# A change to a kernel

A Trainium2 kernel in raw Bass. Each change is traced through the code before it is run; then its result is given, and at the end why.

## The inputs

From the reference program:

~~~python
kernel_name = 'mk_conv_seq_d2_conv_nchw128_r2_e094ff'
~~~

The reference program's inputs, by name, type and shape:

~~~text
x: float32 [32, 64, 56, 56]
L0_conv_w1: float32 [64, 64, 3, 3]
L0_conv_gamma1: float32 [64]
L0_conv_beta1: float32 [64]
L0_conv_w2: float32 [64, 64, 3, 3]
L0_conv_gamma2: float32 [64]
L0_conv_beta2: float32 [64]
L1_conv_a: float32 [64]
L1_conv_b: float32 [64]
L1_conv_alpha_table: float32 [32, 8]
L1_conv_mix: float32 [64, 8]
L1_conv_id_gain: float32 [64]
L1_conv_bias: float32 [64]
~~~

## The kernel

This version passes the check below. Parts that the changes do not touch are left out, as marked.

~~~python
from contextlib import ExitStack
import concourse.bass as bass
from concourse import mybir
F32 = mybir.dt.float32
F16 = mybir.dt.float16
BF16 = mybir.dt.bfloat16
I32 = mybir.dt.int32
U16 = mybir.dt.uint16
ALU = mybir.AluOpType
ACT = mybir.ActivationFunctionType
AX = mybir.AxisListType
N, C, H, W = 32, 64, 56, 56
P = 2 * C
PAIRS = N // 2
PX = H * W
HP, WP = H + 2, W + 2
TAPS = 9
ROWS = 7
TILE = ROWS * W
TILES = 4
BANDS = 2
BAND = H // BANDS
EARLY_TILES = 2
EARLY_ROWS = ((0, 15), (27, 43))
LATE_ROWS = ((15, 27), (43, H))
HB = BAND + 2
COUNTS = 2 * TILES
BANK = 512
EPS = 1e-5
SPLIT = 64.0
K = 32
R = 8
CHUNK = PX // 2
CHUNKS = 2 * PAIRS
SUB = CHUNK // 4
QUADS = 4
TABLES = 5
STEPS = 16
CENTRES = STEPS + 1
T_ABS, T_CUBE, T_SQ, T_LIN, T_VAL = range(TABLES)
SIGN_QUADS = (1, 2, 3)
VECTOR_QUADS = (0,)
GROUP = 32
BUFS = 4
COPIES = 256
SHIFT = 192.0
POINT = 2.0 ** 25
TOP = 33 * POINT - 128
WIDEN = 256.0
GAMMA1, BETA1, GAMMA2, BETA2, SP_A, SP_B, ID_GAIN, BIAS, N_PAR = range(9)
(BN1_S, BN1_B, BN2_S, BN2_B, U_S, U_B, U_FLOOR, U_LO, U_HI, NEG_B2, AMP, INV_AMP, CELL_B,
 N_CST) = range(14)
def wait_past(eng, sem, count):
    if not isinstance(count, int) or count > 0:
        eng.wait_ge(sem, count)
# ... lines 56 to 60 left out
def convolutions(nc, sem, keep, wts, par_dram, mix_t, alpha_t, x, y1, y2):
    with ExitStack() as ctx:
        def sb(name, shape, dt=F32):
            return ctx.enter_context(nc.sbuf_tensor(name, shape, dt))
        xin = [sb(f"xin{b}", [P, PX]) for b in range(2)]
        split = [[sb(f"split{b}{part}", [P, HP * WP], F16) for part in range(2)] for b in range(2)]
        band_split = [[sb(f"band_split{b}{part}", [P, 2 * HB * WP], F16) for part in range(2)] for b in range(2)]
        halo = [sb(f"halo{b}", [P, 2 * W]) for b in range(2)]
        yout = [sb(f"yout{b}", [P, PX]) for b in range(2)]
        stats = sb("stats", [P, PAIRS * COUNTS, 6])
        mv = sb("mv", [P, 2])
        mean2 = sb("mean2", [P, 2])
        tmp = sb("tmp", [P, 8])
        raw = [sb(f"w_raw{n}", [P, TAPS * C]) for n in range(2)]
        below = [sb(f"w_below{n}", [P, TAPS * C]) for n in range(2)]
# ... lines 76 to 92 left out
        dhi = sb("dhi", [P, 2, TABLES, QUADS])
        dlo = sb("dlo", [P, 2, TABLES, QUADS])
        acc = ctx.enter_context(nc.psum_tensor("acc", [P, 2 * TILES, BANK], F32))
        ps_small = acc[:, 2 * TILES - 1, TILE:BANK]
        par, cst, avg, thr = keep["par"], keep["cst"], keep["avg"], keep["thr"]
        w_loaded = [sem(f"w_loaded{n}") for n in range(2)]
        small_loaded = sem("small_loaded")
# ... lines 100 to 103 left out
        early_hi = sem("early_hi_done")
        early_lo = sem("early_lo_done")
        halo_hi = sem("halo_hi_done")
        halo_lo = sem("halo_lo_done")
        w_chain = sem("w_chain")
        w_ready = sem("first_weights_ready")
        second_weights_ready = sem("second_weights_ready")
# ... lines 111 to 114 left out
        tile_begun = sem("tile_begun")
        steps_ready = sem("steps_ready")
        chain = sem("table_chain")
        borders_clear = sem("borders_clear")
        band_borders_clear = sem("band_borders_clear")
        normed = sem("normed")
        hi_done = sem("hi_done")
        lo_done = sem("lo_done")
        tile_done = sem("tile_done")
        evacuated = sem("evacuated")
        counted = sem("counted")
        tail = sem("bn_chain")
        stats_ready = sem("stats_ready")
        mean_ready = sem("mean_ready")
        var_ready = sem("var_ready")
        root_ready = sem("root_ready")
        bn_ready = sem("bn_ready")
        spline_ready = sem("spline_constants_ready")
# ... lines 133 to 135 left out
        def inner(t, first, end):
            return t[:, :].rearrange("p (h w) -> p h w", h=HP)[:, 1 + first:1 + end, 1:W + 1]
        def rows(t, first, end):
            return t[:, :].rearrange("p (h w) -> p h w", h=H)[:, first:end, :]
        def pieces(g, conv):
            if isinstance(g, int) and g == 0:
                return [(True, first, end) for first, end in EARLY_ROWS] + [(False, first, end) for first, end in LATE_ROWS]
            return [(False, 0, H)]
        def late(g):
            return g + 2
        def lo_late(g, conv):
            return g + 2 if conv == 0 else PAIRS + 1 + 2 * (g - PAIRS + 1)
        def bands(t):
            return t[:, :].rearrange("p (r h w) -> p r h w", r=2, h=HB)
        def band_inner(t):
            return bands(t)[:, :, 1:1 + BAND, 1:W + 1]
        def halo_row(t, band):
            own = slice(band * C, (band + 1) * C)
            row = HB - 1 if band == 0 else 0
            return bands(t)[own, :, row, 1:W + 1]
        def halo_of(t, band):
            return t[band * C:(band + 1) * C, :].rearrange("p (r w) -> p r w", r=2)
# ... lines 158 to 163 left out
        def is_last(n):
            return n in (half_rounds - 1, 2 * half_rounds - 1)
        @block.sync
        def _(sp):
            for first, end in EARLY_ROWS:
                sp.dma_start(xin[0][:, first * W:end * W], x[0][:, first * W:end * W]).then_inc(early_loaded, 16)
            for half in range(2):
                sp.dma_start(raw[0][half * C:(half + 1) * C, :], wts[0]).then_inc(w_loaded[0], 16)
            for first, end in LATE_ROWS:
                sp.dma_start(xin[0][:, first * W:end * W], x[0][:, first * W:end * W]).then_inc(late_loaded, 16)
            sp.dma_start(xin[1][:, :], x[1]).then_inc(loaded[1], 16)
            for half in range(2):
                sp.dma_start(raw[1][half * C:(half + 1) * C, :], wts[1]).then_inc(w_loaded[1], 16)
                sp.dma_start(par[half * C:(half + 1) * C, :], par_dram).then_inc(small_loaded, 16)
                sp.dma_start(mix_sb[:, half * C:(half + 1) * C], mix_t).then_inc(small_loaded, 16)
# ... lines 179 to 224 left out
        def _(pool):
            done = [0]
            def link(ins):
                done[0] += 1
                ins.then_inc(pool_chain, 1)
                pool.wait_ge(pool_chain, done[0])
            link(pool.memset(avg[:, :], 0.0))
            for base in (0, -C, C):
                link(pool.affine_select(out=avg[:, :], in_=avg[:, :], compare_op=ALU.not_equal, fill=0.5,
                                        base=base, pattern=[[-1, P]], channel_multiplier=1))
            pool.memset(tmp[:, 7:8], 0.0).then_inc(averaging_ready, 1)
            link(pool.memset(ident4[:, :], 0.0))
            for g in range(4):
                link(pool.affine_select(out=ident4[:, :], in_=ident4[:, :], compare_op=ALU.not_equal, fill=1.0,
                                        base=-g * GROUP, pattern=[[-1, GROUP]], channel_multiplier=1))
            link(pool.memset(cst[:, CELL_B:CELL_B + 1], SHIFT - 0.5 + 2.0 ** -10))
            for q in range(QUADS):
                for g in range(4):
                    above = SHIFT + 1 + 2 * (4 * q + g)
                    link(pool.memset(thr[g * GROUP:(g + 1) * GROUP, q:q + 1],
                                     0.5 - above if q in SIGN_QUADS else above))
                    link(pool.memset(keep["above"][g * GROUP:(g + 1) * GROUP, q:q + 1], above))
            pool.wait_ge(w_loaded[1], 32)
            link(pool.tensor_scalar(below[1][:, :], raw[1][:, :], 0.0, None, ALU.is_lt))
            link(pool.tensor_scalar(signs[1][:, :], raw[1][:, :], 0.0, None, ALU.is_gt))
            link(pool.tensor_tensor(signs[1][:, :], signs[1][:, :], below[1][:, :], ALU.subtract))
            pool.wait_ge(w_chain, 2)
            for part in range(2):
                pool.tensor_scalar(keep["w"][1][part][:, :], signs[1][:, :], row_scale[:, part:part + 1],
                                   None, ALU.mult).then_inc(second_weights_ready, 1)
            pool.wait_ge(steps_ready, 1)
            for t in range(TABLES):
                for half in range(2):
                    for q in range(QUADS):
                        for part, d in enumerate((dhi, dlo)):
                            link(pool.tensor_scalar(keep["diag"][part][:, half, t, q, :], ident4[:, :],
                                                    d[:, half, t, q:q + 1], None, ALU.mult))
        @block.scalar
        def _(act):
            def hi_parts(g, b, i, conv):
                if not (isinstance(g, int) and g < 2):
                    act.wait_ge(tile_done, TILES * (g - 1))
                if conv == 1:
                    act.wait_ge(loaded[b], 16 * (half_rounds - 1 + b) + 48 * (i - half_rounds + 1))
                    normed_so_far = 2 * (g - PAIRS)
                    for t in (xin[b], halo[b]):
                        act.activation(t[:, :], t[:, :], ACT.Relu, bias=cst[:, BN1_B:BN1_B + 1],
                                       scale=cst[:, BN1_S:BN1_S + 1]).then_inc(normed, 1)
                    act.wait_ge(normed, normed_so_far + 2)
                    for band in range(BANDS):
                        act.activation(halo_row(band_split[b][0], band), halo_of(halo[b], band),
                                       ACT.Identity, scale=1.0 / SPLIT).then_inc(halo_hi, 1)
                    act.activation(band_inner(band_split[b][0]),
                                   xin[b][:, :].rearrange("p (r h w) -> p r h w", r=2, h=BAND),
                                   ACT.Identity, scale=1.0 / SPLIT).then_inc(hi_done, 1)
                    return
                for early, first, end in pieces(g, conv):
                    if early:
                        act.wait_ge(early_loaded, 32)
                    elif isinstance(g, int) and g == 0:
                        act.wait_ge(late_loaded, 32)
                    else:
                        act.wait_ge(loaded[b], 16 * i + 16 * b)
                    act.activation(inner(split[b][0], first, end), rows(xin[b], first, end),
                                   ACT.Identity, scale=1.0 / SPLIT).then_inc(early_hi if early else hi_done, 1)
            def evacuate(g, b, i, conv):
                wait_past(act, stored[b], 16 * i)
                wait_past(act, counted, COUNTS * (g - 1))
                for part in range(2):
                    act.wait_ge(tile_done, TILES * g + 2 * part + 2)
                    act.activation(yout[b][:, :].rearrange("p (r k x) -> p k r x", r=2, k=TILES)[:, 2 * part:2 * part + 2],
                                   acc[:, 4 * part:4 * part + 4, 0:TILE].rearrange("p (k r) x -> p k r x", r=2),
                                   ACT.Copy).then_inc(evacuated, 1)
            def convolve(conv):
                start = conv * half_rounds
                hi_parts(2 * start, 0, start, conv)
                def body(i, n):
                    hi_parts(2 * i + 1, 1, i, conv)
                    evacuate(2 * i, 0, i, conv)
                    if not is_last(n):
                        hi_parts(2 * i + 2, 0, i + 1, conv)
                    evacuate(2 * i + 1, 1, i, conv)
                rounds(act, conv, body)
                act.wait_ge(var_ready, conv + 1)
                act.activation(tmp[:, 2:3], tmp[:, 1:2], ACT.Sqrt).then_inc(root_ready, 1)
                act.wait_ge(bn_ready, conv + 1)
                if conv == 1:
                    act.wait_ge(spline_ready, 2)
            act.wait_ge(w_chain, 1)
            act.activation(tmp[:, 5:6], row_scale[:, 0:1], ACT.Identity)
            convolve(0)
            convolve(1)
        @block.vector
        def _(dve):
            count = {w_chain: 0, chain: 0, tail: 0}
            def link(ins, of):
                count[of] += 1
                ins.then_inc(of, 1)
                dve.wait_ge(of, count[of])
            for part, scale in enumerate((SPLIT, 1.0)):
                link(dve.memset(row_scale[:, part:part + 1], scale), w_chain)
            for t in (*split[0], *split[1]):
                image = t[:, :].rearrange("p (h w) -> p h w", h=HP)
                dve.memset(image[:, 0:HP:HP - 1, :], 0.0).then_inc(borders_clear, 1)
                dve.memset(image[:, 1:H + 1, 0:WP:WP - 1], 0.0).then_inc(borders_clear, 1)
            def clear_bands():
                for t in (*band_split[0], *band_split[1]):
                    for r in range(2):
                        image = bands(t)[:, r]
                        dve.memset(image[0:C, 0:1, 1:W + 1], 0.0).then_inc(band_borders_clear, 1)
                        dve.memset(image[C:P, HB - 1:HB, 1:W + 1], 0.0).then_inc(band_borders_clear, 1)
                        dve.memset(image[:, :, 0:WP:WP - 1], 0.0).then_inc(band_borders_clear, 1)
            dve.wait_ge(w_loaded[0], 32)
            link(dve.tensor_scalar(below[0][:, :], raw[0][:, :], 0.0, None, ALU.is_lt), w_chain)
            link(dve.scalar_tensor_tensor(out=signs[0][:, :], in0=raw[0][:, :], scalar=0.0, in1=below[0][:, :],
# ... lines 340 to 343 left out
            def lo_parts(g, b, conv):
                if conv == 1:
                    for band in range(BANDS):
                        dve.wait_ge(halo_hi, 2 * (g - PAIRS) + band + 1)
                        dve.scalar_tensor_tensor(out=halo_row(band_split[b][1], band),
                                                 in0=halo_row(band_split[b][0], band), scalar=-SPLIT,
                                                 in1=halo_of(halo[b], band), op0=ALU.mult,
                                                 op1=ALU.add).then_inc(halo_lo, 1)
                    dve.wait_ge(hi_done, late(g))
                    for r in range(2):
                        image = xin[b][:, r * CHUNK:(r + 1) * CHUNK].rearrange("p (h w) -> p h w", h=BAND)
                        dve.scalar_tensor_tensor(out=band_inner(band_split[b][1])[:, r],
                                                 in0=band_inner(band_split[b][0])[:, r], scalar=-SPLIT, in1=image,
                                                 op0=ALU.mult, op1=ALU.add).then_inc(lo_done, 1)
                    return
                for early, first, end in pieces(g, conv):
                    if early:
                        dve.wait_ge(early_hi, 1 + EARLY_ROWS.index((first, end)))
                    elif (first, end) in LATE_ROWS:
                        dve.wait_ge(hi_done, late(g) - 1 + LATE_ROWS.index((first, end)))
                    else:
                        dve.wait_ge(hi_done, late(g))
                    dve.scalar_tensor_tensor(out=inner(split[b][1], first, end), in0=inner(split[b][0], first, end),
                                             scalar=-SPLIT, in1=rows(xin[b], first, end), op0=ALU.mult,
                                             op1=ALU.add).then_inc(early_lo if early else lo_done, 1)
            def take_stats(g, b, base):
                for t in range(COUNTS):
                    part, r, k = t // 4, t // 2 % 2, t // 4 * 2 + t % 2
                    dve.wait_ge(evacuated, 2 * g + 1 + part)
                    own = slice((r * TILES + k) * TILE, (r * TILES + k + 1) * TILE)
                    dve.bn_stats(stats[:, bass.ds(COUNTS * (g - base) + t, 1), :], yout[b][:, own]).then_inc(counted, 1)
            def copy_table():
                dve.wait_ge(table_ready, 1)
                dve.tensor_copy(ctl[:, :, 2:K + 2],
                                ps_small[:, 0:3 * K].rearrange("p (l k) -> p l k", l=3)).then_inc(table_copied, 1)
            def normalised_tables():
                def col(c):
                    return cst[:, c:c + 1]
# ... lines 382 to 421 left out
                link(dve.tensor_tensor(keep["first"][:, :], keep["plain"][:, :], halves[:, :], ALU.add), chain)
# ... lines 423 to 431 left out
                def col(c):
                    return cst[:, c:c + 1]
# ... lines 434 to 444 left out
            def spline_constants():
                def col(c):
                    return cst[:, c:c + 1]
                t = tmp[:, 6:7]
                dve.wait_ge(bn_ready, 2)
                link(dve.tensor_scalar(col(NEG_B2), col(BN2_B), -1.0, None, ALU.mult), tail)
                link(dve.tensor_tensor(t, col(U_S), col(BN2_B), ALU.mult), tail)
                link(dve.tensor_tensor(col(U_B), t, col(U_FLOOR), ALU.add), tail)
                link(dve.tensor_tensor(t, par[:, ID_GAIN:ID_GAIN + 1], col(BN2_B), ALU.mult), tail)
                link(dve.tensor_tensor(t, t, par[:, BIAS:BIAS + 1], ALU.add), tail)
                link(dve.tensor_tensor(t, t, col(INV_AMP), ALU.mult), tail)
                for name in ("first", "plain"):
                    first = keep[name][:, T_VAL:T_VAL + 1]
                    dve.tensor_tensor(first, first, t, ALU.add).then_inc(spline_ready, 1)
                dve.wait_ge(spline_ready, 2)
            def norm(conv, s, gamma):
                dve.wait_ge(counted, (conv + 1) * PAIRS * COUNTS)
                dve.bn_aggr(mv[:, :], stats[:, :, :]).then_inc(stats_ready, 1)
                dve.wait_ge(mean_ready, conv + 1)
                link(dve.tensor_copy(mean2[:, :], ps_small[:, 96:98]), tail)
                link(dve.tensor_tensor(tmp[:, 0:1], mv[:, 0:1], mean2[:, 0:1], ALU.subtract), tail)
                link(dve.tensor_tensor(tmp[:, 0:1], tmp[:, 0:1], tmp[:, 0:1], ALU.mult), tail)
                link(dve.tensor_scalar(tmp[:, 0:1], tmp[:, 0:1], EPS, None, ALU.add), tail)
                dve.tensor_tensor(tmp[:, 1:2], tmp[:, 0:1], mean2[:, 1:2], ALU.add).then_inc(var_ready, 1)
                dve.wait_ge(root_ready, conv + 1)
                root, r, t = tmp[:, 2:3], tmp[:, 3:4], tmp[:, 4:5]
                link(dve.reciprocal(r, root), tail)
                link(dve.tensor_tensor(t, r, r, ALU.mult), tail)
                link(dve.tensor_tensor(t, t, tmp[:, 1:2], ALU.mult), tail)
                link(dve.tensor_scalar(t, t, -0.5, 1.5, ALU.mult, ALU.add), tail)
                link(dve.tensor_tensor(r, r, t, ALU.mult), tail)
                scale, bias = cst[:, s:s + 1], cst[:, s + 1:s + 2]
                link(dve.tensor_tensor(scale, r, par[:, gamma:gamma + 1], ALU.mult), tail)
                link(dve.tensor_tensor(t, mean2[:, 0:1], scale, ALU.mult), tail)
                dve.tensor_tensor(bias, par[:, gamma + 1:gamma + 2], t, ALU.subtract).then_inc(bn_ready, 1)
            for conv, (s, gamma) in enumerate(((BN1_S, GAMMA1), (BN2_S, GAMMA2))):
                base = conv * PAIRS
                lo_parts(base, 0, conv)
                def body(i, n):
                    lo_parts(2 * i + 1, 1, conv)
                    take_stats(2 * i, 0, base)
                    if n == half_rounds:
                        steps()
                    if n == 0:
                        copy_table()
                        normalised_tables()
                        clear_bands()
                    if not is_last(n):
                        lo_parts(2 * i + 2, 0, conv)
                    take_stats(2 * i + 1, 1, base)
                    if n == 0:
                        coefficients()
                    if n == half_rounds:
                        position_constants()
# ... lines 499 to 502 left out
        def _(pe):
            def spline_tables():
                pe.wait_ge(small_loaded, 13 * 16)
                pe.wait_ge(evacuated, 2)
                for l, mix in enumerate((mix_sb[:, :], mix_by_group[:, 0, :], mix_by_group[:, 1, :])):
                    mm = pe.matmul(ps_small[:, l * K:(l + 1) * K], mix, alpha_sb[:, :], start=True, stop=True)
                mm.then_inc(table_ready, 1)
            def conv_pair(g, b, weights, conv):
                apart = len(pieces(g, conv)) > 1
                if apart:
                    pe.wait_ge(early_lo, 2)
                else:
                    if conv == 1:
                        pe.wait_ge(halo_lo, 2 * (g - PAIRS) + 2)
                    pe.wait_ge(lo_done, lo_late(g, conv))
                with_tables = isinstance(g, int) and g == 1
                for k in range(TILES):
                    if apart and k == EARLY_TILES:
                        pe.wait_ge(lo_done, lo_late(g, conv))
                    if with_tables and k == 1:
                        spline_tables()
                    if with_tables and k == TILES - 1:
                        pe.wait_ge(table_copied, 1)
                    wait_past(pe, evacuated, 2 * (g - 1) + 1 + (k >= 2))
                    pe.sem_inc(tile_begun, 1)
                    for tap in range(TAPS):
                        dy, dx = divmod(tap, 3)
                        for part in range(2):
                            for r in range(2):
                                own = slice(r * C, (r + 1) * C)
                                for h in range(2):
                                    if conv == 0:
                                        first = h * BAND + k * ROWS + dy
                                        image = split[b][part][:, :].rearrange("p (h w) -> p h w", h=HP)
                                    else:
                                        first = k * ROWS + dy
                                        image = bands(band_split[b][part])[:, h]
                                    mm = pe.matmul(acc[h * C:(h + 1) * C, 2 * k + r, 0:TILE],
                                                   weights[part][own, tap * C:(tap + 1) * C],
                                                   image[own, first:first + ROWS, dx:dx + W],
                                                   start=(tap == 0 and part == 0),
                                                   stop=(tap == TAPS - 1 and part == 1))
                    mm.then_inc(tile_done, 1)
            pe.wait_ge(w_ready, 2)
            pe.wait_ge(borders_clear, 8)
            for conv in range(2):
                def body(i, n):
                    for b in range(2):
                        conv_pair(2 * i + b, b, keep["w"][conv], conv)
                rounds(pe, conv, body)
                pe.wait_ge(stats_ready, conv + 1)
                if conv == 0:
                    pe.wait_ge(band_borders_clear, 24)
                    pe.wait_ge(averaging_ready, 1)
                    pe.wait_ge(second_weights_ready, 2)
                pe.matmul(ps_small[:, 96:98], avg[:, :], mv[:, :], start=True, stop=True).then_inc(mean_ready, 1)
def spline(nc, sem, keep, y2, x, out):
    with ExitStack() as ctx:
        def sb(name, shape, dt=F32):
            return ctx.enter_context(nc.sbuf_tensor(name, shape, dt))
# ... lines 563 to 569 left out
        tab = [ctx.enter_context(nc.psum_tensor(f"tab{s}", [P, 4, BANK], F32)) for s in range(2)]
        cst, par, thr, first = keep["cst"], keep["par"], keep["thr"], keep["first"]
# ... lines 572 to 612 left out
        def _(sp):
            def part(t, i, b):
                return in_front(sp, t[2 * i + b // 2][:, (b % 2) * CHUNK:(b % 2 + 1) * CHUNK])
            def load(i, b):
                c = BUFS * i + b
                ysrc = part(y2, i, b)
                xsrc = part(x, i, b)
                before, free = in_front(sp, c - 1), in_front(sp, 16 * (i + b // BUFS))
                wait_past(sp, offset_ready, before)
                wait_past(sp, cell_ready, before)
                sp.dma_start(place[b % 2][:, :], ysrc).then_inc(y_loaded[b % 2], 16)
                wait_past(sp, stored[b % BUFS], free)
                sp.dma_start(lin[b % BUFS][:, :], xsrc).then_inc(x_loaded[b % BUFS], 16)
            def spread(i, b):
                c = BUFS * i + b
                made, used = in_front(sp, c + 1), in_front(sp, vector_masks(c - 2))
                used_signs = in_front(sp, sign_masks(c - 2))
                sp.wait_ge(cell_ready, made)
                wait_past(sp, mask_ready, used)
                wait_past(sp, sign_mask_ready, used_signs)
                first_two = isinstance(c, int) and c < 2
                for g in range(2 if first_two else 4):
                    for j in range(4):
                        sp.dma_start(cell4[b % 2][g * GROUP:(g + 1) * GROUP, j, :],
                                     cell[b % 2][j * GROUP:(j + 1) * GROUP, :]).then_inc(copied[b % 2], 16)
            def store(i, b):
                dst = part(out, i, b)
                made = in_front(sp, BUFS * i + b + 1)
                sp.wait_ge(whole, made)
                sp.dma_start(dst, lin[b % BUFS][:, :]).then_inc(stored[b % BUFS], 16)
            spread(0, 0)
            load(0, 2)
            spread(0, 1)
            def body(i, b, n):
                if exists(n, b - 1):
                    store(i, b - 1)
                if exists(n, b + 3):
                    load(i, b + 3)
                if exists(n, b + 2):
                    spread(i, b + 2)
            rounds(sp, body)
            store(CHUNKS // BUFS - 1, BUFS - 1)
            for b in range(BUFS):
                sp.wait_ge(stored[b], 16 * (CHUNKS // BUFS))
        @block.scalar
        def _(act):
            def position(i, b):
                act.wait_ge(sum_ready, BUFS * i + b + 1)
                act.activation(place[b % 2][:, :], lin[b % BUFS][:, :], ACT.Identity, bias=cc(U_B),
                               scale=cc(U_S)).then_inc(place_ready, 1)
            def cells(i, b):
                act.wait_ge(fixed_ready, BUFS * i + b + 1)
                wait_past(act, copied[b % 2], 256 * (2 * i + b // 2))
                upper = place[b % 2][:, :].bitcast(U16)[:, 1:2 * CHUNK:2]
                act.activation(cell[b % 2][:, :], upper, ACT.Identity, bias=cc(CELL_B),
                               scale=2.0 ** -9).then_inc(cell_ready, 1)
            def spread(i, b):
                act.wait_ge(cell_ready, BUFS * i + b + 1)
                for g in range(2, 4):
                    for j in range(4):
                        act.dma_start(cell4[b % 2][g * GROUP:(g + 1) * GROUP, j, :],
                                      cell[b % 2][j * GROUP:(j + 1) * GROUP, :]).then_inc(copied[b % 2], 16)
            def sides(i, b):
                c = BUFS * i + b
                act.wait_ge(offset_ready, c + 1)
                wait_past(act, cubes_ready, c)
                act.activation(side[:, :], offset[b % 2][:, :], ACT.Abs, scale=1 / POINT).then_inc(side_ready, 1)
            def sign_mask(i, b, q):
                act.wait_ge(copied[b % 2], 256 * (2 * i + b // 2 + 1))
                wait_past(act, table_ready, TABLES * (BUFS * i + b - 1))
                act.activation(mask[b % 2][q][:, :, :], cell4[b % 2][:, :, :], ACT.Sign,
                               bias=thr[:, q:q + 1]).then_inc(sign_mask_ready, 1)
            position(0, 0)
            cells(0, 0)
            spread(0, 0)
            position(0, 1)
            cells(0, 1)
            spread(0, 1)
            sides(0, 0)
            def body(i, b, n):
                following, after = exists(n, b + 1), exists(n, b + 2)
                if after:
                    position(i, b + 2)
                if following:
                    sign_mask(i, b + 1, SIGN_QUADS[0])
                if after:
                    cells(i, b + 2)
                if following:
                    sign_mask(i, b + 1, SIGN_QUADS[1])
                    sign_mask(i, b + 1, SIGN_QUADS[2])
                    sides(i, b + 1)
            rounds(act, body)
# ... lines 705 to 806 left out
        def _(pe):
            def table(i, b, t):
                c = BUFS * i + b
                wait_past(pe, table_used, TABLES * c + t - 1)
                for q in range(QUADS):
                    if t == 0 and isinstance(c, int) and c == 0:
                        pe.wait_ge(mask_ready, q + 1)
                    elif t == 0 and q in SIGN_QUADS:
                        pe.wait_ge(sign_mask_ready, sign_masks(c - 1) + SIGN_QUADS.index(q) + 1)
                    elif t == 0:
                        pe.wait_ge(mask_ready, vector_masks(c - 1) + VECTOR_QUADS.index(q) + 1)
                    for sub in range(4):
                        for part in range(2):
                            for j in range(4):
                                mm = pe.matmul(tab[(b + t) % 2][j * GROUP:(j + 1) * GROUP, sub, 0:SUB],
                                               keep["diag"][part][:, j % 2, t, q, :],
                                               mask[b % 2][q][:, j, sub * SUB:(sub + 1) * SUB],
                                               start=(q == 0 and part == 0),
                                               stop=(q == QUADS - 1 and part == 1))
                mm.then_inc(table_ready, 1)
            def body(i, b, n):
                for t in range(TABLES):
                    table(i, b, t)
            for i in range(CHUNKS // BUFS):
                for b in range(BUFS):
                    body(i, b, i)
def build(nc, x, w1, w2, par_dram, mix_t, alpha_t, out):
    y1 = nc.dram_tensor("y1_scratch", (PAIRS, P, PX), F32).ap()
    y2 = nc.dram_tensor("y2_scratch", (PAIRS, P, PX), F32).ap()
    x_pairs = x.rearrange("(j a) c h w -> j (a c) (h w)", a=2)
    out_pairs = out.rearrange("(j a) c h w -> j (a c) (h w)", a=2)
    with ExitStack() as ctx:
        def sb(name, shape, dt=F32):
            return ctx.enter_context(nc.sbuf_tensor(name, shape, dt))
        def sem(name):
            return ctx.enter_context(nc.semaphore(name))
        keep = {
            "par": sb("par_sb", [P, N_PAR]),
            "cst": sb("cst", [P, N_CST]),
            "avg": sb("avg", [P, P]),
            "thr": sb("thr", [P, QUADS]),
            "first": sb("first", [P, TABLES]),
# ... lines 849 to 859 left out
def kernel(x, L0_conv_w1, L0_conv_gamma1, L0_conv_beta1, L0_conv_w2, L0_conv_gamma2, L0_conv_beta2,
# ... lines 861 to 874 left out
    args = [nc.dram_tensor("in_" + name, a.shape, F32, kind="ExternalInput").ap() for name, a in arrays.items()]
    out = nc.dram_tensor("out", (N, C, H, W), F32, kind="ExternalOutput").ap()
# ... lines 877 to 880 left out
~~~

## The check

Each version is built for the chip and then run in the instruction-level simulator with its race detector on. The run must end, and the outputs must be finite and agree with the reference within bounds. A version can fail by a data race, a semaphore race, a deadlock, NaN or inf, wrong values, a read of memory that it has not written, or a refusal by the build. The simulator fills memory that was never written with NaN and refuses most reads of bytes that still belong to an earlier tile. The race detector takes semaphore waits and drains, with what follows from them, as order. Queue order serves between TensorE's matmuls and transposes, except in the row-tile case below; on another engine it does not order a compute instruction's write after an earlier compute instruction's read, whatever the distance. It also counts as data races, when nothing orders them, two engines on one PSUM bank and 32-partition quadrant, reads included; two matmuls from different row tiles of one tiling mode into one bank and quadrant; and two Pool instructions in which different Q7 cores both read or both write the same 16 partitions, the cores being counted from each operand's start partition. A wait on an engine's compute instruction covers its earlier compute instructions. Most reads of SBUF or PSUM bytes last written under another tensor's name are refused, padding included.

## Change 1, to the kernel above

~~~diff
--- before.py
+++ after.py
@@ -23,6 +23,7 @@
 EARLY_TILES = 2
 EARLY_ROWS = ((0, 15), (27, 43))
 LATE_ROWS = ((15, 27), (43, H))
+BAND_PIECES = ((0, 15), (15, BAND))
 HB = BAND + 2
 COUNTS = 2 * TILES
 BANK = 512
@@ -69,6 +70,10 @@
         yout = [sb(f"yout{b}", [P, PX]) for b in range(2)]
         stats = sb("stats", [P, PAIRS * COUNTS, 6])
         mv = sb("mv", [P, 2])
+        most = sb("mean_var_of_most", [P, 2])
+        most_scaled = sb("scaled_mean_var_of_most", [P, 2])
+        rest = sb("mean_var_of_rest", [P, 2])
+        apart2 = sb("between", [P, 2])
         mean2 = sb("mean2", [P, 2])
         tmp = sb("tmp", [P, 8])
         raw = [sb(f"w_raw{n}", [P, TAPS * C]) for n in range(2)]
@@ -118,6 +123,8 @@
         borders_clear = sem("borders_clear")
         band_borders_clear = sem("band_borders_clear")
         normed = sem("normed")
+        band_early_hi = sem("early_band_hi_done")
+        band_early_lo = sem("early_band_lo_done")
         hi_done = sem("hi_done")
         lo_done = sem("lo_done")
         tile_done = sem("tile_done")
@@ -141,6 +148,8 @@
             if isinstance(g, int) and g == 0:
                 return [(True, first, end) for first, end in EARLY_ROWS] + [(False, first, end) for first, end in LATE_ROWS]
             return [(False, 0, H)]
+        def split_up(g, conv):
+            return isinstance(g, int) and g == conv * PAIRS
         def late(g):
             return g + 2
         def lo_late(g, conv):
@@ -167,8 +176,6 @@
         def _(sp):
             for first, end in EARLY_ROWS:
                 sp.dma_start(xin[0][:, first * W:end * W], x[0][:, first * W:end * W]).then_inc(early_loaded, 16)
-            for half in range(2):
-                sp.dma_start(raw[0][half * C:(half + 1) * C, :], wts[0]).then_inc(w_loaded[0], 16)
             for first, end in LATE_ROWS:
                 sp.dma_start(xin[0][:, first * W:end * W], x[0][:, first * W:end * W]).then_inc(late_loaded, 16)
             sp.dma_start(xin[1][:, :], x[1]).then_inc(loaded[1], 16)
@@ -244,6 +251,17 @@
                     link(pool.memset(thr[g * GROUP:(g + 1) * GROUP, q:q + 1],
                                      0.5 - above if q in SIGN_QUADS else above))
                     link(pool.memset(keep["above"][g * GROUP:(g + 1) * GROUP, q:q + 1], above))
+            cleared = [0]
+            def clear(region):
+                cleared[0] += 1
+                pool.memset(region, 0.0).then_inc(band_borders_clear, 1)
+                pool.wait_ge(band_borders_clear, cleared[0])
+            for t in (*band_split[0], *band_split[1]):
+                for r in range(2):
+                    image = bands(t)[:, r]
+                    clear(image[0:C, 0:1, 1:W + 1])
+                    clear(image[C:P, HB - 1:HB, 1:W + 1])
+                    clear(image[:, :, 0:WP:WP - 1])
             pool.wait_ge(w_loaded[1], 32)
             link(pool.tensor_scalar(below[1][:, :], raw[1][:, :], 0.0, None, ALU.is_lt))
             link(pool.tensor_scalar(signs[1][:, :], raw[1][:, :], 0.0, None, ALU.is_gt))
@@ -259,14 +277,33 @@
                         for part, d in enumerate((dhi, dlo)):
                             link(pool.tensor_scalar(keep["diag"][part][:, half, t, q, :], ident4[:, :],
                                                     d[:, half, t, q:q + 1], None, ALU.mult))
+        def x_bands(b, first, end):
+            return xin[b][:, :].rearrange("p (r h w) -> p r h w", r=2, h=BAND)[:, :, first:end]
+        def split_bands(b, part, first, end):
+            return band_inner(band_split[b][part])[:, :, first:end]
         @block.scalar
         def _(act):
+            def first_bands(b):
+                for early, (first, end) in zip((True, False), BAND_PIECES):
+                    for t in (x_bands(b, first, end), halo[b][:, :]) if early else (x_bands(b, first, end),):
+                        act.activation(t, t, ACT.Relu, bias=cst[:, BN1_B:BN1_B + 1],
+                                       scale=cst[:, BN1_S:BN1_S + 1]).then_inc(normed, 1)
+                    act.wait_ge(normed, 2 if early else 3)
+                    if early:
+                        for band in range(BANDS):
+                            act.activation(halo_row(band_split[b][0], band), halo_of(halo[b], band),
+                                           ACT.Identity, scale=1.0 / SPLIT).then_inc(halo_hi, 1)
+                    act.activation(split_bands(b, 0, first, end), x_bands(b, first, end), ACT.Identity,
+                                   scale=1.0 / SPLIT).then_inc(band_early_hi if early else hi_done, 1)
             def hi_parts(g, b, i, conv):
                 if not (isinstance(g, int) and g < 2):
                     act.wait_ge(tile_done, TILES * (g - 1))
                 if conv == 1:
                     act.wait_ge(loaded[b], 16 * (half_rounds - 1 + b) + 48 * (i - half_rounds + 1))
-                    normed_so_far = 2 * (g - PAIRS)
+                    if split_up(g, conv):
+                        first_bands(b)
+                        return
+                    normed_so_far = 2 * (g - PAIRS) + 1
                     for t in (xin[b], halo[b]):
                         act.activation(t[:, :], t[:, :], ACT.Relu, bias=cst[:, BN1_B:BN1_B + 1],
                                        scale=cst[:, BN1_S:BN1_S + 1]).then_inc(normed, 1)
@@ -291,6 +328,8 @@
                 wait_past(act, stored[b], 16 * i)
                 wait_past(act, counted, COUNTS * (g - 1))
                 for part in range(2):
+                    if isinstance(g, int) and g % PAIRS == PAIRS - 1:
+                        act.wait_ge(counted, COUNTS * g + 4 * part + 4)
                     act.wait_ge(tile_done, TILES * g + 2 * part + 2)
                     act.activation(yout[b][:, :].rearrange("p (r k x) -> p k r x", r=2, k=TILES)[:, 2 * part:2 * part + 2],
                                    acc[:, 4 * part:4 * part + 4, 0:TILE].rearrange("p (k r) x -> p k r x", r=2),
@@ -310,6 +349,8 @@
                 act.wait_ge(bn_ready, conv + 1)
                 if conv == 1:
                     act.wait_ge(spline_ready, 2)
+            for half in range(2):
+                act.dma_start(raw[0][half * C:(half + 1) * C, :], wts[0]).then_inc(w_loaded[0], 16)
             act.wait_ge(w_chain, 1)
             act.activation(tmp[:, 5:6], row_scale[:, 0:1], ACT.Identity)
             convolve(0)
@@ -327,13 +368,6 @@
                 image = t[:, :].rearrange("p (h w) -> p h w", h=HP)
                 dve.memset(image[:, 0:HP:HP - 1, :], 0.0).then_inc(borders_clear, 1)
                 dve.memset(image[:, 1:H + 1, 0:WP:WP - 1], 0.0).then_inc(borders_clear, 1)
-            def clear_bands():
-                for t in (*band_split[0], *band_split[1]):
-                    for r in range(2):
-                        image = bands(t)[:, r]
-                        dve.memset(image[0:C, 0:1, 1:W + 1], 0.0).then_inc(band_borders_clear, 1)
-                        dve.memset(image[C:P, HB - 1:HB, 1:W + 1], 0.0).then_inc(band_borders_clear, 1)
-                        dve.memset(image[:, :, 0:WP:WP - 1], 0.0).then_inc(band_borders_clear, 1)
             dve.wait_ge(w_loaded[0], 32)
             link(dve.tensor_scalar(below[0][:, :], raw[0][:, :], 0.0, None, ALU.is_lt), w_chain)
             link(dve.scalar_tensor_tensor(out=signs[0][:, :], in0=raw[0][:, :], scalar=0.0, in1=below[0][:, :],
@@ -349,6 +383,15 @@
                                                  in0=halo_row(band_split[b][0], band), scalar=-SPLIT,
                                                  in1=halo_of(halo[b], band), op0=ALU.mult,
                                                  op1=ALU.add).then_inc(halo_lo, 1)
+                    if split_up(g, conv):
+                        for early, (first, end) in zip((True, False), BAND_PIECES):
+                            dve.wait_ge(band_early_hi if early else hi_done, 1 if early else late(g))
+                            for r in range(2):
+                                dve.scalar_tensor_tensor(out=split_bands(b, 1, first, end)[:, r],
+                                                         in0=split_bands(b, 0, first, end)[:, r], scalar=-SPLIT,
+                                                         in1=x_bands(b, first, end)[:, r], op0=ALU.mult,
+                                                         op1=ALU.add).then_inc(band_early_lo if early else lo_done, 1)
+                        return
                     dve.wait_ge(hi_done, late(g))
                     for r in range(2):
                         image = xin[b][:, r * CHUNK:(r + 1) * CHUNK].rearrange("p (h w) -> p h w", h=BAND)
@@ -366,6 +409,16 @@
                     dve.scalar_tensor_tensor(out=inner(split[b][1], first, end), in0=inner(split[b][0], first, end),
                                              scalar=-SPLIT, in1=rows(xin[b], first, end), op0=ALU.mult,
                                              op1=ALU.add).then_inc(early_lo if early else lo_done, 1)
+            def take_last_stats(g, base):
+                for t in range(COUNTS):
+                    k, r = divmod(t, 2)
+                    dve.wait_ge(tile_done, TILES * g + k + 1)
+                    dve.bn_stats(stats[:, COUNTS * (g - base) + t, :], acc[:, 2 * k + r, 0:TILE]).then_inc(counted, 1)
+            def most_of_stats(conv):
+                dve.wait_ge(counted, (conv * PAIRS + PAIRS - 1) * COUNTS)
+                link(dve.bn_aggr(most[:, :], stats[:, 0:(PAIRS - 1) * COUNTS, :]), tail)
+                link(dve.tensor_scalar(most_scaled[:, :], most[:, :], 1 - 1 / PAIRS, None, ALU.mult), tail)
+                link(dve.tensor_scalar(most_scaled[:, 1:2], most_scaled[:, 1:2], EPS, None, ALU.add), tail)
             def take_stats(g, b, base):
                 for t in range(COUNTS):
                     part, r, k = t // 4, t // 2 % 2, t // 4 * 2 + t % 2
@@ -447,36 +500,44 @@
                     return cst[:, c:c + 1]
                 t = tmp[:, 6:7]
                 dve.wait_ge(bn_ready, 2)
+                link(dve.scalar_tensor_tensor(out=col(U_B), in0=col(U_S), scalar=col(BN2_B), in1=col(U_FLOOR),
+                                              op0=ALU.mult, op1=ALU.add), tail)
                 link(dve.tensor_scalar(col(NEG_B2), col(BN2_B), -1.0, None, ALU.mult), tail)
-                link(dve.tensor_tensor(t, col(U_S), col(BN2_B), ALU.mult), tail)
-                link(dve.tensor_tensor(col(U_B), t, col(U_FLOOR), ALU.add), tail)
-                link(dve.tensor_tensor(t, par[:, ID_GAIN:ID_GAIN + 1], col(BN2_B), ALU.mult), tail)
-                link(dve.tensor_tensor(t, t, par[:, BIAS:BIAS + 1], ALU.add), tail)
-                link(dve.tensor_tensor(t, t, col(INV_AMP), ALU.mult), tail)
+                link(dve.scalar_tensor_tensor(out=t, in0=par[:, ID_GAIN:ID_GAIN + 1], scalar=col(BN2_B),
+                                              in1=par[:, BIAS:BIAS + 1], op0=ALU.mult, op1=ALU.add), tail)
                 for name in ("first", "plain"):
                     first = keep[name][:, T_VAL:T_VAL + 1]
-                    dve.tensor_tensor(first, first, t, ALU.add).then_inc(spline_ready, 1)
+                    dve.scalar_tensor_tensor(out=first, in0=t, scalar=col(INV_AMP), in1=first, op0=ALU.mult,
+                                             op1=ALU.add).then_inc(spline_ready, 1)
                 dve.wait_ge(spline_ready, 2)
             def norm(conv, s, gamma):
                 dve.wait_ge(counted, (conv + 1) * PAIRS * COUNTS)
-                dve.bn_aggr(mv[:, :], stats[:, :, :]).then_inc(stats_ready, 1)
+                link(dve.bn_aggr(rest[:, :], stats[:, (PAIRS - 1) * COUNTS:PAIRS * COUNTS, :]), tail)
+                gap, square = apart2[:, 0:1], apart2[:, 1:2]
+                link(dve.tensor_tensor(gap, rest[:, 0:1], most[:, 0:1], ALU.subtract), tail)
+                link(dve.scalar_tensor_tensor(out=mv[:, :], in0=rest[:, :], scalar=1 / PAIRS, in1=most_scaled[:, :],
+                                              op0=ALU.mult, op1=ALU.add), tail)
+                link(dve.scalar_tensor_tensor(out=square, in0=gap, scalar=(PAIRS - 1) / PAIRS ** 2, in1=gap,
+                                              op0=ALU.mult, op1=ALU.mult), tail)
+                dve.tensor_tensor(mv[:, 1:2], mv[:, 1:2], square, ALU.add).then_inc(stats_ready, 1)
                 dve.wait_ge(mean_ready, conv + 1)
-                link(dve.tensor_copy(mean2[:, :], ps_small[:, 96:98]), tail)
-                link(dve.tensor_tensor(tmp[:, 0:1], mv[:, 0:1], mean2[:, 0:1], ALU.subtract), tail)
-                link(dve.tensor_tensor(tmp[:, 0:1], tmp[:, 0:1], tmp[:, 0:1], ALU.mult), tail)
-                link(dve.tensor_scalar(tmp[:, 0:1], tmp[:, 0:1], EPS, None, ALU.add), tail)
-                dve.tensor_tensor(tmp[:, 1:2], tmp[:, 0:1], mean2[:, 1:2], ALU.add).then_inc(var_ready, 1)
+                dve.wait_ge(stats_ready, conv + 1)
+                var, minus_mean = tmp[:, 1:2], mean2[:, 0:1]
+                link(dve.tensor_tensor(tmp[:, 0:1], mv[:, 0:1], ps_small[:, 96:97], ALU.subtract), tail)
+                dve.scalar_tensor_tensor(out=var, in0=tmp[:, 0:1], scalar=tmp[:, 0:1], in1=ps_small[:, 97:98],
+                                         op0=ALU.mult, op1=ALU.add).then_inc(var_ready, 1)
+                link(dve.tensor_scalar(minus_mean, ps_small[:, 96:97], -1.0, None, ALU.mult), tail)
                 dve.wait_ge(root_ready, conv + 1)
+                dve.wait_ge(var_ready, conv + 1)
                 root, r, t = tmp[:, 2:3], tmp[:, 3:4], tmp[:, 4:5]
                 link(dve.reciprocal(r, root), tail)
-                link(dve.tensor_tensor(t, r, r, ALU.mult), tail)
-                link(dve.tensor_tensor(t, t, tmp[:, 1:2], ALU.mult), tail)
+                link(dve.scalar_tensor_tensor(out=t, in0=r, scalar=var, in1=r, op0=ALU.mult, op1=ALU.mult), tail)
                 link(dve.tensor_scalar(t, t, -0.5, 1.5, ALU.mult, ALU.add), tail)
-                link(dve.tensor_tensor(r, r, t, ALU.mult), tail)
                 scale, bias = cst[:, s:s + 1], cst[:, s + 1:s + 2]
-                link(dve.tensor_tensor(scale, r, par[:, gamma:gamma + 1], ALU.mult), tail)
-                link(dve.tensor_tensor(t, mean2[:, 0:1], scale, ALU.mult), tail)
-                dve.tensor_tensor(bias, par[:, gamma + 1:gamma + 2], t, ALU.subtract).then_inc(bn_ready, 1)
+                link(dve.scalar_tensor_tensor(out=scale, in0=r, scalar=t, in1=par[:, gamma:gamma + 1],
+                                              op0=ALU.mult, op1=ALU.mult), tail)
+                dve.scalar_tensor_tensor(out=bias, in0=minus_mean, scalar=scale, in1=par[:, gamma + 1:gamma + 2],
+                                         op0=ALU.mult, op1=ALU.add).then_inc(bn_ready, 1)
             for conv, (s, gamma) in enumerate(((BN1_S, GAMMA1), (BN2_S, GAMMA2))):
                 base = conv * PAIRS
                 lo_parts(base, 0, conv)
@@ -488,10 +549,13 @@
                     if n == 0:
                         copy_table()
                         normalised_tables()
-                        clear_bands()
                     if not is_last(n):
                         lo_parts(2 * i + 2, 0, conv)
-                    take_stats(2 * i + 1, 1, base)
+                    if is_last(n):
+                        most_of_stats(conv)
+                        take_last_stats(2 * i + 1, base)
+                    else:
+                        take_stats(2 * i + 1, 1, base)
                     if n == 0:
                         coefficients()
                     if n == half_rounds:
@@ -507,43 +571,65 @@
                 for l, mix in enumerate((mix_sb[:, :], mix_by_group[:, 0, :], mix_by_group[:, 1, :])):
                     mm = pe.matmul(ps_small[:, l * K:(l + 1) * K], mix, alpha_sb[:, :], start=True, stop=True)
                 mm.then_inc(table_ready, 1)
-            def conv_pair(g, b, weights, conv):
-                apart = len(pieces(g, conv)) > 1
-                if apart:
+            def taps(b, weights, conv, k, parts):
+                for tap in range(TAPS):
+                    dy, dx = divmod(tap, 3)
+                    for part in parts:
+                        for r in range(2):
+                            own = slice(r * C, (r + 1) * C)
+                            for h in range(2):
+                                if conv == 0:
+                                    first = h * BAND + k * ROWS + dy
+                                    image = split[b][part][:, :].rearrange("p (h w) -> p h w", h=HP)
+                                else:
+                                    first = k * ROWS + dy
+                                    image = bands(band_split[b][part])[:, h]
+                                mm = pe.matmul(acc[h * C:(h + 1) * C, 2 * k + r, 0:TILE],
+                                               weights[part][own, tap * C:(tap + 1) * C],
+                                               image[own, first:first + ROWS, dx:dx + W],
+                                               start=(tap == 0 and part == 0),
+                                               stop=(tap == TAPS - 1 and part == 1))
+                return mm
+            def opening_pair(g, b, weights, conv):
+                if conv == 0:
+                    pe.wait_ge(w_ready, 1)
+                    pe.wait_ge(early_hi, 2)
+                else:
+                    pe.wait_ge(halo_hi, 2)
+                    pe.wait_ge(band_early_hi, 1)
+                for k in range(EARLY_TILES):
+                    wait_past(pe, evacuated, 2 * (g - 1) + 1)
+                    pe.sem_inc(tile_begun, 1)
+                    taps(b, weights, conv, k, (0,))
+                if conv == 0:
+                    pe.wait_ge(w_ready, 2)
                     pe.wait_ge(early_lo, 2)
                 else:
-                    if conv == 1:
-                        pe.wait_ge(halo_lo, 2 * (g - PAIRS) + 2)
-                    pe.wait_ge(lo_done, lo_late(g, conv))
+                    pe.wait_ge(halo_lo, 2)
+                    pe.wait_ge(band_early_lo, 2)
+                for k in range(EARLY_TILES):
+                    taps(b, weights, conv, k, (1,)).then_inc(tile_done, 1)
+                pe.wait_ge(lo_done, lo_late(g, conv))
+                for k in range(EARLY_TILES, TILES):
+                    wait_past(pe, evacuated, 2 * (g - 1) + 2)
+                    pe.sem_inc(tile_begun, 1)
+                    taps(b, weights, conv, k, range(2)).then_inc(tile_done, 1)
+            def conv_pair(g, b, weights, conv):
+                if split_up(g, conv):
+                    opening_pair(g, b, weights, conv)
+                    return
+                if conv == 1:
+                    pe.wait_ge(halo_lo, 2 * (g - PAIRS) + 2)
+                pe.wait_ge(lo_done, lo_late(g, conv))
                 with_tables = isinstance(g, int) and g == 1
                 for k in range(TILES):
-                    if apart and k == EARLY_TILES:
-                        pe.wait_ge(lo_done, lo_late(g, conv))
                     if with_tables and k == 1:
                         spline_tables()
                     if with_tables and k == TILES - 1:
                         pe.wait_ge(table_copied, 1)
                     wait_past(pe, evacuated, 2 * (g - 1) + 1 + (k >= 2))
                     pe.sem_inc(tile_begun, 1)
-                    for tap in range(TAPS):
-                        dy, dx = divmod(tap, 3)
-                        for part in range(2):
-                            for r in range(2):
-                                own = slice(r * C, (r + 1) * C)
-                                for h in range(2):
-                                    if conv == 0:
-                                        first = h * BAND + k * ROWS + dy
-                                        image = split[b][part][:, :].rearrange("p (h w) -> p h w", h=HP)
-                                    else:
-                                        first = k * ROWS + dy
-                                        image = bands(band_split[b][part])[:, h]
-                                    mm = pe.matmul(acc[h * C:(h + 1) * C, 2 * k + r, 0:TILE],
-                                                   weights[part][own, tap * C:(tap + 1) * C],
-                                                   image[own, first:first + ROWS, dx:dx + W],
-                                                   start=(tap == 0 and part == 0),
-                                                   stop=(tap == TAPS - 1 and part == 1))
-                    mm.then_inc(tile_done, 1)
-            pe.wait_ge(w_ready, 2)
+                    taps(b, weights, conv, k, range(2)).then_inc(tile_done, 1)
             pe.wait_ge(borders_clear, 8)
             for conv in range(2):
                 def body(i, n):
~~~

### Trace

**Step 1. The hunks in order.**
- `BAND_PIECES = ((0, 15), (15, 28))`.
- SBUF `most`, `most_scaled`, `rest`, `apart2`, each [128, 2].
- Semaphores `band_early_hi`, `band_early_lo`.
- `split_up`: integer g = 0 (conv 0) or 16 (conv 1).
- The `raw[0]` loads (`w_loaded[0]`) leave the sync queue.
- Pool takes the 24 `band_split` border memsets.
- `x_bands`, `split_bands`, and `first_bands` on ScalarE.
- `hi_parts`: `normed_so_far` gains 1.
- `evacuate`: a wait on `counted` for g = 15 and 31.
- ScalarE issues the `raw[0]` loads.
- `clear_bands` is removed from VectorE.
- `lo_parts`: two pieces for g = 16.
- `take_last_stats` reads `acc` banks 0 to 7; `most_of_stats` aggregates slots 0 to 119.
- `spline_constants` and `norm` are fused; `norm` reads `ps_small` directly.
- The last round calls the new statistics functions.
- TensorE: `taps`, `opening_pair`; the `w_ready` wait moves into it.

**Step 2. What is left out.** `rounds` is not printed, so whether g is a Python integer in the first and last rounds is not visible. The increments of `w_ready` (lines 340 to 343) are not printed either. Step 7 treats both cases of g.

**Step 3. Weights and borders.** Are the moved loads still counted? Two loads give 32, and `dve.wait_ge(w_loaded[0], 32)` stands unchanged.

Each Pool memset is followed by `pool.wait_ge(band_borders_clear, cleared[0])`, so `image[C:P, ...]`, whose cores are counted from partition 64, is ordered against its neighbours. The count is 4 × 2 × 3 = 24, matching `pe.wait_ge(band_borders_clear, 24)`. Pool writes row 0 on partitions 0:64, row 29 on 64:128, and columns 0 and 57. `halo_row` writes row 29 on 0:64 and row 0 on 64:128, columns 1 to 56. The bytes are disjoint. The removed `clear_bands` held no waits.

**Step 4. `opening_pair`, conv 0, g = 0.** Do tiles 0 and 1 read only early rows? For h = 0, `first` runs from 0 to 9, so padded rows 0 to 15, image rows up to 14, inside (0, 15). For h = 1, `first` runs from 28 to 37, so padded rows 28 to 43, image rows 27 to 42, inside (27, 43). `early_hi` 2 covers part 0 and `early_lo` 2 covers part 1.

`start` is set at tap 0 of part 0 in banks 0 to 3, one group per bank and column half. The part 1 pass carries no `start` and adds. `tile_done` still rises by 4 for the pair, and tiles 2 and 3 sit behind `lo_done` 2.

**Step 5. `opening_pair`, conv 1, g = 16.** Tiles 0 and 1 read padded rows 0 to 15, band rows up to 14, inside (0, 15). Row 0 is border or halo, covered by `halo_hi` 2 and `halo_lo` 2.
- `normed`: g = 16 gives 2, then 3. For g = 17, `normed_so_far` = 3 and the wait is 5. For g = 31 it is 31 and the wait 33, which equals 3 + 2 × 15.
- `hi_done`: conv 0 leaves 2 + 15 = 17, and the late piece makes 18 = `late(16)`.
- `lo_done`: 17 + 2 = 19 = `lo_late(16, 1)`.
- `evacuated`: 31 before banks 0 to 3, 32 before banks 4 to 7.

All four counts agree.

**Step 6. `take_last_stats`, g = 15.** t = 0, 1 wait on `tile_done` 61 and read banks 0, 1 while TensorE writes banks 2, 3. t = 6, 7 wait on 64 and read banks 6, 7. The ScalarE reads of pair 14 precede these through the TensorE wait on `evacuated` 29 and 30. `counted` goes from 120 to 128. With integer g, ScalarE part 0 waits for 124 and reads banks 0 to 3 while VectorE is in banks 4 to 7. Part 1 waits for 128. ScalarE and `bn_stats` are thus kept apart by `act.wait_ge(counted, COUNTS * g + 4 * part + 4)`.

**Step 7. Bank 7 after `counted` reaches 128.** `ps_small = acc[:, 2 * TILES - 1, TILE:BANK]` is bank 7, columns 392 to 511, all partitions. ScalarE part 1 reads `acc[:, 4:8, 0:TILE]`, bank 7 included. Is that read ordered against the mean matmul?

Before the change, `take_stats` held `dve.wait_ge(evacuated, 2 * g + 1 + part)`, so `counted` 128 implied `evacuated` 32, and `stats_ready` followed. For the last pair that function is replaced, and `take_last_stats` waits only on `tile_done`.

Two chains now leave `counted` = 128:
- ScalarE: the wait, the copy out of banks 4 to 7, `evacuated` 32.
- VectorE: `norm`, four links on `tail`, then `stats_ready` 1. TensorE waits on `stats_ready`, `band_borders_clear`, `averaging_ready` and `second_weights_ready`, then runs `pe.matmul(ps_small[:, 96:98], avg, mv)`.

The last `evacuated` value TensorE waited on is 2 × 14 + 2 = 30. The last one VectorE waited on, in `take_stats(14)`, is also 30. The Pool semaphores come from the kernel's start. Nothing carries 32 to the matmul. The Trainium skill, page "PSUM — Partial Sum Buffer", states that two engines on one bank and quadrant collide even at different addresses, and the check counts it as a data race.

VectorE's read of `ps_small[:, 96:97]` after `mean_ready` 1 is likewise unordered against the ScalarE copy; `root_ready`, the first ScalarE signal it takes, comes later. If g were not an integer there, the `counted` wait would be skipped and ScalarE would meet `bn_stats` in the same banks. Bank 7 is unguarded in both cases.

**Step 8. The arithmetic of `norm`.** The mean is rest/16 + 15/16 × most. The variance is the same weighting plus gap² × 15/256, plus `EPS` from `most_scaled`, which the 0.5/0.5 averaging keeps once. `var` = (own mean − average)² + average variance, correct for two equal halves. `scale` = r × t × gamma and `bias` = −mean × scale + beta match the old chain. Each `ps_small` instruction has one PSUM tensor input.

`most` is written after `counted` 120 and `rest` after 128, each linked before its first read. `mv` is read after `stats_ready` and `var` after `var_ready`. The fused `spline_constants` gives the same `U_B`, `NEG_B2` and `first` terms.

**Step 9. Weighing.** The counts, row ranges and formulas of steps 3 to 6 and 8 close. The fault of step 7 is a missing order, present on every schedule, and is met at the end of conv 0: the ScalarE copy from bank 7 against the mean matmul and the VectorE reads of `ps_small`. It recurs at g = 31. An earlier stop could only come from the unprinted lines, and the printed code shows none. The forecast is a data race in the form of a PSUM bank conflict.

Verdict before the run: it fails with a data race (chance of passing: 6 in 100).

### Result

The version failed with a data race.

~~~text
PsumBankConflict: PSUM bank conflict (core 0): PE WRITE(acc) and the earlier Activation READ(acc) both use PSUM bank 7, partitions 0-31, and nothing orders them: the earlier instruction is Activation instruction #54 and engine PE is only synchronized with Activation instructions through #52.
Prior Instruction I-663 : ACT Activation wait:S[tile_done]>=64 out=[dt.float32@yout1_set+784:[[3136, 128], [392, 2], [1568, 2], [1, 392]]] in=[dt.float32@acc_set+2048:[[4096, 128], [512, 4], [1, 392]], 0, 1, 0] func=ActivationFunctionType.Copy  update:S[evacuated]++1
Current Instruction I-3437 :  PE Matmult wait:S[second_weights_ready]>=2 out=[dt.float32@acc_set+4072:[[4096, 128], [1, 2]]] in=[dt.float32@mv_set:[[2, 128], [1, 2]], dt.float32@avg_set:[[128, 128], [1, 128]]] start_tensor_calc=True stop_tensor_calc=True tile_size=(128, 128) tile_position=(0, 0)  update:S[mean_ready]++1
~~~

## Trying a fix

Step 7 found this fault: the mean matmul (`start=True`, `mean_ready`) meets ScalarE's bank 7 copy, which waits on `tile_done` 64; PE is ordered only through #52, not #54. The repair must carry `evacuated` 32, then 64, to TensorE; `mean_ready` passes it to VectorE.

~~~diff
--- before.py
+++ after.py
@@ -638,4 +638,5 @@
                 rounds(pe, conv, body)
                 pe.wait_ge(stats_ready, conv + 1)
+                pe.wait_ge(evacuated, 2 * PAIRS * (conv + 1))
                 if conv == 0:
                     pe.wait_ge(band_borders_clear, 24)
~~~

The copies out of `acc` raise `evacuated` twice per pair, so 32 and 64 are reached exactly at the ends of the two convolutions. ScalarE needs only `counted`, `tile_done` and `stored` for them, none of which follows the mean matmul, so no cycle arises. VectorE's reads of `ps_small` follow through `mean_ready`. The remaining risk is a later fault hidden by this one, in the second convolution or the unprinted lines. Chance of passing: 86 in 100.

The patched version passed the check.

The run confirms that waiting for `evacuated` 32 and 64 before the mean matmul removes the reported conflict, and that no other fault stops the check; the patched version was not run on a chip. The patch cures the fault, and `mean_ready` also orders VectorE's reads. It gives up the matmul's overlap with the last part 1 copy. By the printed code, moving the mean to spare columns of banks 0 to 3 would need only 31 and 63.

## Why change 1 failed

Two engines on one PSUM bank and 32-partition quadrant collide even on disjoint columns; the message and the Trainium skill, page "PSUM — Partial Sum Buffer", give this rule. Before the change, `take_stats` waited for `evacuated` 32 before its last `bn_stats`, and `stats_ready` carried that order to TensorE. For the last pair `take_last_stats` waits only on `tile_done`, so `stats_ready` no longer covers the copy. A chip is harmed whenever the two accesses overlap (not run).

The trace in hindsight. Step 7 decided it. Step 2 left open whether g is an integer in the last round, since `rounds` is not printed; the literal `tile_done` 64 on I-663 makes an integer likely, and the patched version's pass agrees with steps 3 to 6 and 8 in the simulator. Step 4 rested on the unprinted `w_ready` increments. The second fault of step 7, VectorE reading `ps_small[:, 96:97]` against the same copy, was not reported; in the patched version `mean_ready` orders those reads after the copy.

To carry over. When a change replaces a function that held a semaphore wait, list every later access that was ordered through that wait by way of other semaphores. Check in particular small PSUM regions kept in the spare columns of a bank that another engine still reads.
